# A change to a kernel

A Trainium2 kernel in raw Bass. Each change is traced through the code before it is run; then its result is given, and at the end why.

## The inputs

From the reference program:

~~~python
kernel_name = 'mk_perceiver_d2_seqx_r8_75a08e'
~~~

The reference program's inputs, by name, type and shape:

~~~text
x: float32 [8, 32, 256]
ctx_2048: float32 [8, 512, 256]
mask_BxS2_bk0: bool [8, 512]
L0_xattn_ln_w: float32 [256]
L0_xattn_ln_b: float32 [256]
L0_xattn_wq: float32 [2048, 256]
L0_xattn_wq_scale: float32 []
L0_xattn_q_in_scale: float32 [256]
L0_xattn_wqx: float32 [2048, 256]
L0_xattn_wqx_scale: float32 []
L0_xattn_qx_in_scale: float32 [256]
L0_xattn_wk: float32 [1024, 256]
L0_xattn_wk_scale: float32 []
L0_xattn_k_in_scale: float32 [256]
L0_xattn_wv: float32 [1024, 256]
L0_xattn_wv_scale: float32 []
L0_xattn_v_in_scale: float32 [256]
L0_xattn_w_kv_x: float32 [2048, 256]
L0_xattn_qln_w: float32 [128]
L0_xattn_qln_b: float32 [128]
L0_xattn_kln_w: float32 [128]
L0_xattn_kln_b: float32 [128]
L0_xattn_qxln_w: float32 [128]
L0_xattn_qxln_b: float32 [128]
L0_xattn_kxln_w: float32 [128]
L0_xattn_kxln_b: float32 [128]
L0_xattn_wproj: float32 [256, 4096]
L0_xattn_proj_w_scale: float32 []
L0_xattn_proj_in_scale: float32 []
L0_xattn_proj_smooth: float32 [4096]
L0_attn_Wxproj: float32 [129, 256]
L0_attn_Winproj: float32 [64, 256]
L0_attn_Woutproj: float32 [256, 64]
L0_attn_conv_w: float32 [256, 1, 4]
L0_attn_conv_b: float32 [256]
L0_attn_A_log: float32 [64]
L0_attn_D: float32 [256]
L0_ffn_Wr: float32 [256, 8]
L0_ffn_Wg: float32 [8, 256, 256]
L0_ffn_Wu: float32 [8, 256, 256]
L0_ffn_Wd: float32 [8, 256, 256]
L1_attn_Wq: float32 [256, 256]
L1_attn_Wk: float32 [256, 64]
L1_attn_Wv: float32 [256, 64]
L1_attn_Wo: float32 [256, 256]
L1_ffn_lut: float32 [16]
L1_ffn_gate_idx: int32 [688, 256]
L1_ffn_up_idx: int32 [688, 256]
L1_ffn_down_idx: int32 [256, 688]
~~~

## The kernel

This version passes the check below. Parts that the changes do not touch are left out, as marked.

~~~python
from contextlib import ExitStack
import concourse.bass as bass
from concourse import mybir
fp32 = mybir.dt.float32
fp32r = mybir.dt.float32r
bf16 = mybir.dt.bfloat16
u16 = mybir.dt.uint16
u8 = mybir.dt.uint8
i32 = mybir.dt.int32
ALU = mybir.AluOpType
ACT = mybir.ActivationFunctionType
AX = mybir.AxisListType.X
DS = bass.DynSlice
B, S, C, NK = 8, 32, 256, 512
T = B * S
TT, CT, KT = T // 128, C // 128, NK // 128
G, HPG, D = 8, 2, 128
NH = G * HPG
NCH = 6
VARIANT = [0, 0, 1, 3, 3, 2]
SCALED = [0, 1, 3, 2]
EPS = 1e-5
SSM = 64
NE = 8
INTER, IPAD = 688, 768
IT = IPAD // 128
LUTN = 16
# ... lines 28 to 72 left out
    at, done = {}, []
# ... lines 74 to 89 left out
RING_AT, RING_OWNER = {}, []
# ... lines 91 to 96 left out
def build(nc, io, out):
    ctx = ExitStack()
    with ctx:
# ... lines 100 to 102 left out
        def tensor(name, dtype):
            with ExitStack() as stack:
                if at[name]:
                    stack.enter_context(nc.sbuf_tensor(f"below_{name}_{dtype}", [128, at[name]], fp32))
                return stack.enter_context(nc.sbuf_tensor(f"{name}_{dtype}", [128, size[name]], dtype))
# ... lines 108 to 111 left out
        PS = ctx.enter_context(nc.psum_tensor("PS", [128, 4096], fp32))
        def sem(name):
            return ctx.enter_context(nc.semaphore(name))
        def buf(name, *dims, skip=0, dtype=fp32):
            n = 1
            for d in dims:
                n *= d
            wide = {fp32: 1, fp32r: 1, i32: 1, bf16: 2, u8: 4}[dtype]
            v = tensors[name, dtype if dtype == fp32r else fp32][:, skip:skip + -(-n // wide)]
            if dtype not in (fp32, fp32r):
                v = v.bitcast(dtype)
            if len(dims) == 2:
                return v.rearrange("p (a b) -> p a b", a=dims[0])
            if len(dims) == 3:
                return v.rearrange("p (a b c) -> p a b c", a=dims[0], b=dims[1])
            return v
        def bank(n, *dims):
            v = PS[:, n * 512:(n + 1) * 512]
            if len(dims) == 2:
                return v[:, 0:dims[0] * dims[1]].rearrange("p (a b) -> p a b", a=dims[0])
            if len(dims) == 3:
                return v[:, 0:dims[0] * dims[1] * dims[2]].rearrange("p (a b c) -> p a b c", a=dims[0], b=dims[1])
            return v
        consts, vec = buf("consts", NCONST), buf("vec", NVEC)
        def const(name):
            return consts[:, CONST[name]]
        def col(name, i=0):
            return vec[:, COL[name].start + i:COL[name].start + i + 1]
        ident, ones = const("ident"), const("ones")
# ... lines 141 to 148 left out
        st, mv = small(NH, 6), small(NH, 2)
        var, rs0, rs, nt = small(32), small(32), small(32), small(32)
        inv_scale, inv_smooth = small(4 * CT), small(2 * NH)
        amax, asum = small(32), small(32)
        ssq, krs0, krs = small(2, KT, G), small(KT, G), small(2, KT, G)
        kvar, knt, eps = small(KT, G), small(KT, G), small(1)
# ... lines 155 to 162 left out
        mixw, mixt = small(TT, NE), small(TT, NE)
        iota8, wide = small(TT, NE), small(128)
        attends = small(TT)
        assert _at[0] <= 936, _at
        x = buf("x", TT, C)
        h, hT = buf("h", TT, C), buf("hT", CT, T)
# ... lines 169 to 173 left out
        ln_var, ln_rstd, ln_done = sem("ln_var"), sem("ln_rstd"), sem("ln_done")
# ... lines 175 to 213 left out
        def newton(dve, step, r, r0, v, t):
            step(nc.vector.tensor_tensor(t, r0, r0, ALU.mult))
            step(nc.vector.scalar_tensor_tensor(t, t, -0.5, v, ALU.mult, ALU.mult))
            step(nc.vector.scalar_tensor_tensor(r, t, 1.5, r0, ALU.add, ALU.mult))
# ... lines 218 to 228 left out
        def act_rstd(act, step, n, k, src=None, scale=1.0):
            act.wait_ge(ln_var, k + 1)
            step(nc.scalar.activation(rs0[:, 0:n], mv[:, 0:n, 1] if src is None else src, ACT.Ln, scale=scale, bias=eps))
            nc.scalar.activation(rs0[:, 0:n], rs0[:, 0:n], ACT.Exp, scale=-0.5).then_inc(ln_rstd, 1)
# ... lines 233 to 255 left out
        RAW_SLOT = {0: 0, 1: 1, 2: 0, 3: 1, 4: 0}
# ... lines 257 to 279 left out
        lutw = buf("lutw", 3, CT * IPAD)
# ... lines 281 to 292 left out
        def keep_clock(n, nb):
            for _ in range(n):
                nc.tensor.matmul(bank(nb), busy[:, 0:128], busy, start=True, stop=True)
# ... lines 296 to 485 left out
            def step(b, k, prev=True, more=True, next_context=True):
                if more:
                    split_A(act, b + 1)
                if b:
                    for m in range(3):
                        leaf(act, b - 1, m)
                if prev:
                    inverse(b - 1)
                if next_context:
                    split_context(b + 2, k)
                if more:
                    for t in range(KT):
                        squares(b + 1, 1 - k, t)
                    key_rstd(b + 1, 1 - k)
                exponentials(b, k)
# ... lines 501 to 533 left out
        LUT_STEPS = 6
        def leaf(act, k, m):
            if k == 0:
                act.wait_ge(bits_ready, m + 1)
            elif k == 1:
                act.wait_ge(lut_term, m + 1)
            else:
                act.wait_ge(lut_added[m], 16 * (k - 1))
            nc.scalar.activation(lutt[:, m, :], low_bit[:, m, :], ACT.Identity, scale=lut_gap[:, k:k + 1],
                                 bias=col("lut", 2 * k)).then_inc(lut_leaf, 1)
        def term(dve, k, m):
            dve.wait_ge(lut_leaf, 3 * k + m + 1)
            nc.vector.scalar_tensor_tensor(lutt[:, m, :] if k else lutw[:, m, :], idx[:, m, :], float(2 * k),
                                           lutt[:, m, :], ALU.is_equal, ALU.mult).then_inc(lut_term, 1)
# ... lines 548 to 566 left out
        def loop_dve(dve, self_step, quantize_core):
# ... lines 568 to 676 left out
            def read_values(p, hf):
                dve.wait_ge(v_full, 2 * p + hf + 1)
                src = bank(3 if hf else 7, 8, 64)
# ... lines 680 to 682 left out
            def quantize_values(p, hf):
# ... lines 684 to 686 left out
                dst = catx[:, heads, DS(2 * S * p, 2 * S)]
# ... lines 688 to 744 left out
        keysT_all, keys_all = buf("keysT", CT, B, NK), buf("keys", B, KT, C)
        o_ = [0]
        def ssm(*dims):
# ... lines 748 to 755 left out
        sx, sy, sz, su, sa = (ssm(T)[0:SSM, :] for _ in range(5))
        wr = buf("ssmw", CT, NE, skip=4 * CT * SSM + C)
        assert o_[0] <= 2 * 2 * CT * T, o_
        wgu = [buf(name, 2, CT * C, skip=2 * k * CT * C) for name in ("gu_a", "gu_b") for k in range(2)]
        wdn = buf("down", NE, CT * C)
        wgu_lo = [buf(name, 2, CT * C, skip=2 * k * CT * C, dtype=fp32r) for name in ("gu_a", "gu_b") for k in range(2)]
        wgu_hi = [buf("gu_hi", 2, CT * C, skip=2 * k * CT * C, dtype=fp32r) for k in range(2)]
# ... lines 763 to 769 stand in the diff
        mask_u8 = buf("maskraw", TT, NK, dtype=u8)
        mask_raw = buf("maskraw", TT, NK // 4, dtype=i32)
        pr = buf("probs", TT, NK)
        pT = buf("probs", TT, KT * 128, skip=TT * NK)
        r_ = [0]
        def rot(*dims):
# ... lines 776 to 781 left out
        wq_r, wk_r, wv_r, wo_r = rot(CT, 512), rot(2 * CT, 128), rot(CT, 256), rot(2, C)
        qr = buf("rotact", 4, T)
        kr, kt2 = buf("rotact", T, skip=2048), buf("rotact", T, skip=2304)
        vr = buf("rotact", TT, 256, skip=2560)
        rs_ = buf("probs", 32, 32)
        rp_ = buf("rotact", 32, 32, skip=3072)
        oT = buf("probs", 2, T, skip=1024)
        sgf, hm = buf("ffn", IT, T), buf("ffn", IT, T, skip=IT * T)
        ld_w = {n: sem("ld_" + n) for n in ("ssm", "keysT", "keys", "mask", "rot")}
        ld_e, ld_down = [sem(f"ld_experts{n}") for n in range(4)], sem("ld_down")
        x_ready, turned, hT_ready, diag_d, hpad_zero = (sem(n) for n in (
# ... lines 793 to 795 left out
        route_full, gap_ready, gap_exp, gu_full, silu_ready, act_ready, down_full, moe_added = (sem(n) for n in (
            "route_full", "gap_ready", "gap_exp", "gu_full", "silu_ready", "act_ready", "down_full", "moe_added"))
        mask_ready, sc_full, sc_shift, sc_exp, pt_full, pt_ready, read_full = (sem(n) for n in (
            "mask_ready", "sc_full", "sc_shift", "sc_exp", "pt_full", "pt_ready", "read_full"))
        qkv_full, rot_ready, v_ready, rsc_full, rsc_shift, rsc_exp, rp_ready, rmix_full, oT_ready, wo_full = (
            sem(n) for n in ("qkv_full", "rot_ready", "v_ready", "rsc_full", "rsc_shift", "rsc_exp", "rp_ready",
                             "rmix_full", "oT_ready", "wo_full"))
# ... lines 803 to 809 stand in the diff
            sp.dma_start(w_ssmo, io["ssm_out"]).then_inc(ld_w["ssm"], 16)
            sp.dma_start(wr, io["router"]).then_inc(ld_w["ssm"], 16)
            sp.wait_ge(kx_full, 64)
            for e in range(4):
                sp.dma_start(wgu[e], io["gate_up"][e]).then_inc(ld_e[e], 16)
            sp.wait_ge(st_full, 32)
            sp.dma_start(wdn, io["down"]).then_inc(ld_down, 16)
            sp.wait_ge(loop_over, 3)
            for j in range(TT):
                for b4 in range(4):
                    sp.dma_start(mask_raw[32 * b4:32 * b4 + 32, j, :],
                                 io["mask"][4 * j + b4:4 * j + b4 + 1, :].broadcast_to([32, NK // 4])).then_inc(ld_w["mask"], 16)
            sp.wait_ge(proj_out, 2)
            for b in range(B):
                sp.dma_start(keysT_all[:, :, b, :], io["ctxT"][b]).then_inc(ld_w["keysT"], 16)
            for b in range(4):
                sp.dma_start(keys_all[:, b, :, :], io["ctx"][b]).then_inc(ld_w["keys"], 16)
            for e in range(4, NE):
# ... lines 828 to 834 stand in the diff
            sp.dma_start(wo_r, io["wo_rot"]).then_inc(ld_w["rot"], 16)
            for j in range(TT):
                sp.wait_ge(x_ready, XC["ffn"] + j)
                sp.dma_start(out[:, j, :], x[:, j, :]).then_inc(stored, 16)
            sp.wait_ge(stored, 16 * TT)
        def tail_pe(pe):
            def turn_norm(k, banks):
                for j in range(TT):
                    pe.wait_ge(ln_done, 2 * k + j)
                    for c in range(CT):
                        last = nc.tensor.transpose(bank(banks[j], CT, 128)[:, c, :], h[:, j, c * 128:c * 128 + 128], ident)
                    last.then_inc(turned, 1)
            keep_clock(14, 7)
            turn_norm(1, (1, 6))
            pe.wait_ge(ld_w["ssm"], 48)
            pe.wait_ge(hT_ready, 1)
# ... lines 851 to 873 left out
            keep_clock(11, 6)
            turn_norm(2, (6, 3))
            pe.wait_ge(hT_ready, 2)
            o = bank(7, TT, NE)
            for j in range(TT):
                for c in range(CT):
# ... lines 880 to 1022 stand in the diff
                last = nc.scalar.activation(diagD[:, c, :], ident, ACT.Copy, scale=col("ssm_d", c))
            last.then_inc(diag_d, 1)
            act_rstd(act, step, TT, 7)
            step(nc.scalar.activation(negA[0:SSM, :], col("a_log")[0:SSM, :], ACT.Exp))
            step(nc.scalar.activation(negA[0:SSM, :], negA[0:SSM, :], ACT.Copy, scale=-1.0))
# ... lines 1028 to 1030 left out
            nc.scalar.activation(sy, sy, ACT.Ln, bias=ones[0:SSM, 0:1]).then_inc(soft_out, 1)
            act.wait_ge(soft_in, 1)
            nc.scalar.activation(sa, sx, ACT.Exp, scale=negA[0:SSM, :]).then_inc(decay, 1)
            def hi_of_experts(e):
                act.wait_ge(ld_e[e % 4], 16 * (e // 4 + 1))
                if e > 1:
                    act.wait_ge(gu_full, 2 * e - 2)
                nc.scalar.activation(wgu_hi[e % 2], wgu[e % 4], ACT.Copy).then_inc(gu_hi_ready, 1)
            hi_of_experts(0)
            hi_of_experts(1)
            act_rstd(act, step, TT, 8)
            act.wait_ge(hT_ready, 2)
# ... lines 1043 to 1084 stand in the diff
            pool.wait_ge(gu_full, 3)
            step(nc.gpsimd.tensor_copy(mask, mask_u8))
            nc.gpsimd.tensor_scalar(negm, mask, -1.0, 1e30, ALU.add, ALU.mult).then_inc(mask_ready, 1)
            add_terms(pool, LUT_STEPS)
            add_terms(pool, LUT_STEPS + 1)
        def tail_dve(dve, step):
            def norm(k):
                dve.wait_ge(x_ready, k)
                stats(dve, step, TT, [x[:, j, :] for j in range(TT)], 6 + k)
                for j in range(TT):
                    nc.vector.tensor_scalar(h[:, j, :], x[:, j, :], mv[:, j, 0:1], rs[:, j:j + 1],
                                            ALU.subtract, ALU.mult).then_inc(ln_done, 1)
            def read_turned(k, banks):
                for j in range(TT):
                    dve.wait_ge(turned, 2 * k - 1 + j)
                    last = nc.vector.tensor_copy(hT[:, :, j * 128:j * 128 + 128], bank(banks[j], CT, 128))
                last.then_inc(hT_ready, 1)
# ... lines 1102 to 1136 left out
            dve.wait_ge(decay, 1)
            step(nc.vector.memset(sa.rearrange("p (b s) -> p b s", b=B)[:, :, 0:1], 0.0))
            step(nc.vector.tensor_tensor_scan(sy, sa, su, 0.0, ALU.mult, ALU.add))
            nc.vector.tensor_tensor(sz, sy, bank(2)[0:SSM, T:2 * T], ALU.mult).then_inc(hm_ready, 1)
            def lo_of_experts(e):
# ... lines 1142 to 1154 stand in the diff
            step(nc.vector.tensor_copy(logit, bank(7, TT, NE)))
            def over(a):
                return a.unsqueeze(2).broadcast_to([128, TT, NE])
            for k in range(2):
                step(nc.vector.tensor_reduce(top[:, k, :], logit, AX, ALU.max))
                step(nc.vector.tensor_tensor(eq, logit, over(top[:, k, :]), ALU.is_equal))
                step(nc.vector.scalar_tensor_tensor(cand, eq, -float(NE), iota8, ALU.mult, ALU.add))
# ... lines 1162 to 1165 left out
            nc.vector.tensor_tensor(gate2[:, 1, :], top[:, 1, :], top[:, 0, :], ALU.subtract).then_inc(gap_ready, 1)
            dve.wait_ge(gap_exp, 1)
            step(nc.vector.tensor_scalar(gate2[:, 1, :], gate2[:, 0, :], 1.0, None, ALU.add))
            step(nc.vector.reciprocal(prob[:, 0, :], gate2[:, 1, :]))
            step(nc.vector.tensor_tensor(prob[:, 1, :], prob[:, 0, :], gate2[:, 0, :], ALU.mult))
# ... lines 1171 to 1276 stand in the diff
            sp.dma_start(x, io["x"]).then_inc(ld_x, 16)
            sp.dma_start(vec, io["vectors"]).then_inc(ld_const, 16)
            sp.dma_start(consts, io["consts"]).then_inc(ld_const, 16)
            sp.dma_start(wch[0], io["chunks"][0]).then_inc(ld_chunk[0], 16)
# ... lines 1281 to 1315 left out
        def _(pe):
# ... lines 1317 to 1366 left out
            def scores_core(n):
# ... lines 1368 to 1375 left out
                for g in range(4):
                    for j in range(TT):
                        for b4 in range(4):
                            q0, t0, c0 = 32 * b4, 128 * j + 32 * b4, (2 * g + j) * 64
# ... lines 1380 to 1382 left out
            def mix_core(n):
# ... lines 1384 to 1389 left out
                for g in range(4):
                    for j in range(TT):
                        for b4 in range(4):
                            q0, c0 = 32 * b4, (2 * g + j) * 64
# ... lines 1394 to 1417 left out
        def _(act):
# ... lines 1419 to 1426 left out
            def read_chunk(n, quarters=range(4)):
                for q in quarters:
# ... lines 1429 to 1436 left out
                    dst = v if n == 5 else raw[RAW_SLOT[n]]
                    nc.scalar.activation(dst[:, j, hf * 512:hf * 512 + 512], bank(q), ACT.Copy,
                                         scale=col("w_scale", VARIANT[n])).then_inc(proj_read, 1)
# ... lines 1440 to 1456 left out
            def read_turn(n, dst, w, b):
                for i in range(4):
                    act.wait_ge(ring_full, RING_AT[f"turn{n}"] + i + 1)
                    src = bank(4 + (RING_AT[f"turn{n}"] + i) % 4, 2, T)
# ... lines 1461 to 1663 left out
    cos, sin = np.cos(ang), np.sin(ang)
    sin = sin * np.where(d % 2 == 0, -1.0, 1.0)[:, None]
    mixed = np.where((np.arange(128) % 32 < 16)[:, None], cos, sin)
# ... lines 1667 to 1715 left out
~~~

## The check

Each version is built for the chip and then run in the instruction-level simulator with its race detector on. The run must end, and the outputs must be finite and agree with the reference within bounds. A version can fail by a data race, a semaphore race, a deadlock, NaN or inf, wrong values, a read of memory that it has not written, or a refusal by the build. The simulator fills memory that was never written with NaN and refuses most reads of bytes that still belong to an earlier tile.

## Change 1, to the kernel above

~~~diff
--- before.py
+++ after.py
@@ -763,7 +763,7 @@
         hT_hi, hT_lo = buf("hT_hi", CT, T, dtype=fp32r), buf("hT_lo", CT, T, dtype=fp32r)
         hT_hi_ready, hT_split, gu_hi_ready, gu_split = (sem(n) for n in (
             "hT_hi_ready", "hT_split", "gu_hi_ready", "gu_split"))
-        sg = [buf("moe", CT * T, skip=2 * k * CT * T) for k in range(2)]
+        sg = [buf("moe", CT, T, skip=2 * k * CT * T) for k in range(2)]
         am = [buf("moe", CT, T, skip=(2 * k + 1) * CT * T) for k in range(2)]
         mask = buf("mask", TT, NK)
         negm = buf("mask", TT, NK, skip=TT * NK)
@@ -803,7 +803,19 @@
         ffn_full, ffn_silu, ffn_ready, ffn_out, stored = (sem(n) for n in (
             "ffn_full", "ffn_silu", "ffn_ready", "ffn_out", "stored"))
         oT_ready_act, pt_ready_act = sem("oT_ready_act"), sem("pt_ready_act")
-        XC = {"proj": 1, "ssm": 2, "moe": 3, "read": 4, "rot": 5, "ffn": 6}
+        XC = {"proj": 1, "ssm": 2, "moe": 3, "read": 5, "rot": 7, "ffn": 9}
+        ITEMS = [(e, (0, 1)) for e in range(NE - 2)] + [(e, (j,)) for j in range(TT) for e in (NE - 2, NE - 1)]
+        def tokens(halves):
+            return slice(128 * halves[0], 128 * halves[-1] + 128)
+        def same_place(n):
+            return n - 2 if n < 8 else n - 4
+        def gate_bank(n):
+            return {8: 6, 9: 0}.get(n, 2 * (n % 2))
+        TURNED = {(3, 0): 2, (3, 1): 3, (4, 0): 4, (4, 1): 5, (5, 0): 1, (5, 1): 5}
+        SCORED, PROBED, READ, KEYED, ASKED, VALUED = (6, 7), (0, 1), (2, 3), (6, 1), (7, 2), (0, 3)
+        MIXED, PROJECTED = ((0, 1, 2, 3), (4, 5, 6, 7)), (0, 4)
+        HIDDEN, SUMMED = ((2, 3, 6, 7), (0, 1, 4, 5)), (2, 3)
+        FFN_PARTS = ((0, 4), (4, 6))
         def tail_sync(sp):
             sp.wait_ge(st_full, 28)
             sp.dma_start(w_ssm, io["ssm_in"]).then_inc(ld_w["ssm"], 16)
@@ -828,7 +840,7 @@
                 sp.wait_ge(gu_full, 2 * (e - 4) + 2)
                 sp.dma_start(wgu[e - 4], io["gate_up"][e]).then_inc(ld_e[e - 4], 16)
                 sp.dma_start(keys_all[:, e, :, :], io["ctx"][e]).then_inc(ld_w["keys"], 16)
-            sp.wait_ge(x_ready, XC["moe"])
+            sp.wait_ge(x_ready, XC["moe"] + 1)
             sp.dma_start(wq_r, io["wq_rot"]).then_inc(ld_w["rot"], 16)
             sp.dma_start(wk_r.rearrange("p (a c) n -> p a c n", a=2), io["wk_rot"]).then_inc(ld_w["rot"], 16)
             sp.dma_start(wv_r, io["wv_rot"]).then_inc(ld_w["rot"], 16)
@@ -880,143 +892,176 @@
                     last = nc.tensor.matmul(o[:, j, :], hT[:, c, j * 128:j * 128 + 128], wr[:, c, :],
                                             start=c == 0, stop=c == CT - 1)
             last.then_inc(route_full, 1)
-            def gate_up(e, k):
+            def gate_up(n):
+                e, halves = ITEMS[n]
+                k, t = n % 2, tokens(halves)
                 pe.wait_ge(gu_split, e + 1)
-                if e > 1:
-                    pe.wait_ge(act_ready, e - 1)
+                if n > 1:
+                    pe.wait_ge(act_ready, 7 if n == 9 else n - 1)
                 for i in range(2):
-                    o = bank(2 * k + i, CT, T)
+                    o = bank(gate_bank(n) + i, CT, T)
                     for m in range(CT):
                         for c in range(CT):
                             w = slice(c * C + m * 128, c * C + m * 128 + 128)
-                            nc.tensor.matmul(o[:, m, :], wgu_hi[k][:, i, w], hT_hi[:, c, :], start=c == 0, stop=False)
-                            nc.tensor.matmul(o[:, m, :], wgu_hi[k][:, i, w], hT_lo[:, c, :], start=False, stop=False)
-                            last = nc.tensor.matmul(o[:, m, :], wgu_lo[e % 4][:, i, w], hT_hi[:, c, :],
+                            nc.tensor.matmul(o[:, m, t], wgu_hi[k][:, i, w], hT_hi[:, c, t], start=c == 0, stop=False)
+                            nc.tensor.matmul(o[:, m, t], wgu_hi[k][:, i, w], hT_lo[:, c, t], start=False, stop=False)
+                            last = nc.tensor.matmul(o[:, m, t], wgu_lo[e % 4][:, i, w], hT_hi[:, c, t],
                                                     start=False, stop=c == CT - 1)
                     last.then_inc(gu_full, 1)
-            def down(e, k):
-                pe.wait_ge(act_ready, e + 1)
-                if e:
-                    pe.wait_ge(moe_added, e)
+            def down(n):
+                e, halves = ITEMS[n]
+                k = n % 2
+                pe.wait_ge(act_ready, n + 1)
+                if n:
+                    pe.wait_ge(moe_added, n)
                 o = bank(4 + k, TT, C)
-                for j in range(TT):
+                for j in halves:
                     for m in range(CT):
                         last = nc.tensor.matmul(o[:, j, :], am[k][:, m, j * 128:j * 128 + 128],
                                                 wdn[:, e, m * C:(m + 1) * C], start=m == 0, stop=m == CT - 1)
                 last.then_inc(down_full, 1)
             pe.wait_ge(hT_split, 1)
-            gate_up(0, 0)
-            gate_up(1, 1)
+            gate_up(0)
+            gate_up(1)
             pe.wait_ge(ld_down, 16)
-            down(0, 0)
-            for e in range(2, NE):
-                gate_up(e, e % 2)
-                down(e - 1, (e - 1) % 2)
-            down(7, 1)
-            keep_clock(20, 6)
-            turn_norm(3, (6, 3))
-            pe.wait_ge(hT_ready, 3)
-            pe.wait_ge(ld_w["keysT"], 16 * B)
-            for j in range(TT):
+            down(0)
+            for n in range(2, 7):
+                gate_up(n)
+                down(n - 1)
+            gate_up(7)
+            gate_up(8)
+            down(6)
+            gate_up(9)
+            down(7)
+            down(8)
+            down(9)
+            def turn_half(k, j):
+                pe.wait_ge(ln_done, 2 * k + j)
+                for c in range(CT):
+                    last = nc.tensor.transpose(bank(TURNED[k, j], CT, 128)[:, c, :], h[:, j, c * 128:c * 128 + 128], ident)
+                last.then_inc(turned, 1)
+            def read_scores(j):
+                pe.wait_ge(hT_ready, 3 + j)
                 for c in range(CT):
                     for b in range(4 * j, 4 * j + 4):
                         q0 = 32 * (b % 4)
-                        last = nc.tensor.matmul(bank(j)[q0:q0 + 32, :], hT[:, c, b * S:b * S + S], keysT_all[:, c, b, :],
+                        last = nc.tensor.matmul(bank(SCORED[j])[q0:q0 + 32, :], hT[:, c, b * S:b * S + S], keysT_all[:, c, b, :],
                                                 start=c == 0, stop=c == CT - 1, skip_group_check=True)
                 last.then_inc(sc_full, 1)
-            pe.wait_ge(ld_w["keys"], 16 * B)
-            for j in range(TT):
+            def turn_probs(j):
                 pe.wait_ge(sc_exp, j + 1)
                 for t in range(KT):
-                    last = nc.tensor.transpose(bank(2 + j, KT, 128)[:, t, :], pr[:, j, t * 128:t * 128 + 128], ident)
+                    last = nc.tensor.transpose(bank(PROBED[j], KT, 128)[:, t, :], pr[:, j, t * 128:t * 128 + 128], ident)
                 last.then_inc(pt_full, 1)
-            for j in range(TT):
-                pe.wait_ge(pt_ready_act if j else pt_ready, 1)
+            def read_mix(j):
+                pe.wait_ge(pt_ready_act, j + 1)
                 for t in range(KT):
                     for b in range(4 * j, 4 * j + 4):
                         q0 = 32 * (b % 4)
-                        last = nc.tensor.matmul(bank(4 + j)[q0:q0 + 32, 0:C], pT[:, j, t * 128 + q0:t * 128 + q0 + 32],
+                        last = nc.tensor.matmul(bank(READ[j])[q0:q0 + 32, 0:C], pT[:, j, t * 128 + q0:t * 128 + q0 + 32],
                                                 keys_all[:, b, t, :], start=t == 0, stop=t == KT - 1,
                                                 skip_group_check=True)
-            last.then_inc(read_full, 1)
-            keep_clock(16, 6)
-            turn_norm(4, (6, 7))
-            pe.wait_ge(hT_ready, 4)
-            pe.wait_ge(ld_w["rot"], 64)
-            for i in range(3):
-                o = bank(i, 2, T)
+                last.then_inc(read_full, 1)
+            turn_half(3, 0)
+            pe.wait_ge(ld_w["keysT"], 16 * B)
+            read_scores(0)
+            turn_half(3, 1)
+            read_scores(1)
+            turn_probs(0)
+            pe.wait_ge(ld_w["keys"], 16 * B)
+            pe.wait_ge(moe_added, 11)
+            read_mix(0)
+            turn_probs(1)
+            read_mix(1)
+            def rotary_inputs(j):
+                t = slice(128 * j, 128 * j + 128)
+                pe.wait_ge(hT_ready, 5 + j)
                 for a in range(2):
                     for c in range(CT):
-                        w = wk_r[:, a * CT + c, :] if i == 0 else wq_r[:, c, (2 * i + a - 2) * 128:(2 * i + a - 1) * 128]
-                        last = nc.tensor.matmul(o[:, a, :], w, hT[:, c, :], start=c == 0, stop=c == CT - 1)
+                        last = nc.tensor.matmul(bank(KEYED[j], 4, 128)[:, a, :], wk_r[:, a * CT + c, :], hT[:, c, t],
+                                                start=c == 0, stop=c == CT - 1)
                 last.then_inc(qkv_full, 1)
-            o = bank(5, TT, 256)
-            for j in range(TT):
+                for a in range(4):
+                    for c in range(CT):
+                        last = nc.tensor.matmul(bank(ASKED[j], 4, 128)[:, a, :], wq_r[:, c, a * 128:(a + 1) * 128],
+                                                hT[:, c, t], start=c == 0, stop=c == CT - 1)
+                last.then_inc(qkv_full, 1)
                 for c in range(CT):
-                    last = nc.tensor.matmul(o[:, j, :], hT[:, c, j * 128:j * 128 + 128], wv_r[:, c, :],
+                    last = nc.tensor.matmul(bank(VALUED[j])[:, 0:256], hT[:, c, t], wv_r[:, c, :],
                                             start=c == 0, stop=c == CT - 1)
-            last.then_inc(qkv_full, 1)
-            pe.wait_ge(rot_ready, 1)
-            for g in range(4):
-                for b in range(B):
-                    q0 = 32 * (b % 4)
-                    last = nc.tensor.matmul(bank(g)[q0:q0 + 32, (b // 4) * 128:(b // 4) * 128 + 128],
-                                            kr[32 * g:32 * g + 32, b * S:b * S + S],
-                                            qr[32 * g:32 * g + 32, :, b * S:b * S + S], start=True, stop=True)
-                if g % 2:
-                    last.then_inc(rsc_full, 1)
-            pe.wait_ge(v_ready, 1)
-            keep_clock(28, 6)
-            rpv = rs_.rearrange("p (g j h a) q -> p g j a h q", g=4, j=TT, h=2)
-            for half in range(2):
-                pe.wait_ge(rp_ready, half + 1)
+                last.then_inc(qkv_full, 1)
+            def rotary_scores(j):
+                pe.wait_ge(rot_ready, j + 1)
+                if j:
+                    pe.wait_ge(rsc_shift, 1)
+                for g in range(4):
+                    for b in range(4 * j, 4 * j + 4):
+                        q0 = 32 * (b % 4)
+                        last = nc.tensor.matmul(bank(4 + g)[q0:q0 + 32, 0:128],
+                                                kr[32 * g:32 * g + 32, b * S:b * S + S],
+                                                qr[32 * g:32 * g + 32, :, b * S:b * S + S], start=True, stop=True)
+                last.then_inc(rsc_full, 1)
+            def rotary_mix(j):
+                rpv = rs_.rearrange("p (j g h a) q -> p g j a h q", g=4, j=TT, h=2)
+                pe.wait_ge(v_ready, TT)
+                pe.wait_ge(rp_ready, j + 1)
                 for b4 in range(4):
                     q0 = 32 * b4
-                    for j in range(TT):
-                        for g in (2 * half, 2 * half + 1):
-                            for a in range(2):
-                                last = nc.tensor.matmul(bank(4 + b4)[32 * g:32 * g + 32, j * 64:j * 64 + 64],
-                                                        vr[q0:q0 + 32, j, 128 * a + 32 * g:128 * a + 32 * g + 32],
-                                                        rpv[q0:q0 + 32, g, j, a], start=a == 0, stop=a == 1)
-            last.then_inc(rmix_full, 1)
-            pe.wait_ge(oT_ready, 1)
-            pe.wait_ge(oT_ready_act, 1)
-            o = bank(0, TT, C)
-            for j in range(TT):
+                    for g in range(4):
+                        for a in range(2):
+                            last = nc.tensor.matmul(bank(MIXED[j][b4])[32 * g:32 * g + 32, 0:64],
+                                                    vr[q0:q0 + 32, j, 128 * a + 32 * g:128 * a + 32 * g + 32],
+                                                    rpv[q0:q0 + 32, g, j, a], start=a == 0, stop=a == 1)
+                last.then_inc(rmix_full, 1)
+            def rotary_out(j):
+                pe.wait_ge(oT_ready_act, j + 1)
                 for h2 in range(2):
-                    last = nc.tensor.matmul(o[:, j, :], oT[:, h2, j * 128:j * 128 + 128], wo_r[:, h2, :],
+                    last = nc.tensor.matmul(bank(PROJECTED[j])[:, 0:C], oT[:, h2, j * 128:j * 128 + 128], wo_r[:, h2, :],
                                             start=h2 == 0, stop=h2 == 1)
-            last.then_inc(wo_full, 1)
-            keep_clock(14, 6)
-            turn_norm(5, (6, 7))
-            pe.wait_ge(hT_ready, 5)
+                last.then_inc(wo_full, 1)
+            turn_half(4, 0)
+            pe.wait_ge(sc_shift, 2)
+            pe.wait_ge(ld_w["rot"], 64)
+            rotary_inputs(0)
+            turn_half(4, 1)
+            rotary_scores(0)
+            rotary_inputs(1)
+            rotary_scores(1)
+            keep_clock(7, 1)
+            rotary_mix(0)
+            rotary_out(0)
+            keep_clock(7, 2)
+            rotary_mix(1)
+            def ffn_in(j):
+                t = slice(128 * j, 128 * j + 128)
+                pe.wait_ge(hT_ready, 7 + j)
+                for p, (i0, i1) in enumerate(FFN_PARTS):
+                    for m in range(2):
+                        o = bank(HIDDEN[j][2 * p + m], 4, 128)
+                        for i in range(i0, i1):
+                            for c in range(CT):
+                                w0 = c * IPAD + i * 128
+                                last = nc.tensor.matmul(o[:, i - i0, :], lutw[:, m, w0:w0 + 128], hT[:, c, t],
+                                                        start=c == 0, stop=c == CT - 1)
+                        last.then_inc(ffn_full, 1)
+            def ffn_down(j):
+                for i in range(IT):
+                    if i in (0, 4):
+                        pe.wait_ge(ffn_ready, 2 * j + i // 4 + 1)
+                    last = nc.tensor.matmul(bank(SUMMED[j])[:, 0:C], hm[:, i, j * 128:j * 128 + 128],
+                                            lutw[:, 2, i * C:(i + 1) * C], start=i == 0, stop=i == IT - 1)
+                last.then_inc(ffn_out, 1)
+            turn_half(5, 0)
+            rotary_out(1)
+            pe.wait_ge(rsc_shift, 2)
             for m in range(2):
                 pe.wait_ge(lut_added[m], 16 * (LUTN // 2 - 1))
-            for i in range(IT // 2):
-                for m in range(2):
-                    o = bank(2 * i + m, 2, T)
-                    for a in range(2):
-                        for c in range(CT):
-                            w0 = c * IPAD + (2 * i + a) * 128
-                            last = nc.tensor.matmul(o[:, a, :], lutw[:, m, w0:w0 + 128], hT[:, c, :],
-                                                    start=c == 0, stop=c == CT - 1)
-                    last.then_inc(ffn_full, 1)
+            ffn_in(0)
+            turn_half(5, 1)
+            ffn_in(1)
             pe.wait_ge(lut_added[2], 16 * (LUTN // 2 - 1))
-            for j in range(TT):
-                o = bank(6 + j, TT, C)
-                for i in range(IT):
-                    if j == 0 and i % 2 == 0:
-                        pe.wait_ge(ffn_ready, i // 2 + 1)
-                    last = nc.tensor.matmul(o[:, j, :], hm[:, i, j * 128:j * 128 + 128],
-                                            lutw[:, 2, i * C:(i + 1) * C], start=i == 0, stop=i == IT - 1)
-                last.then_inc(ffn_out, 1)
-        def turn_heads(copy, quadrants, done):
-            for b4 in quadrants:
-                src = bank(4 + b4, TT, 2, S)
-                dst = oT.rearrange("p a (j q) -> p j a q", j=TT)[:, :, :, 32 * b4:32 * b4 + 32]
-                for j in range(TT):
-                    last = copy(dst[:, j], src[:, j])
-            last.then_inc(done, 1)
+            ffn_down(0)
+            ffn_down(1)
         def tail_act(act, step):
             act.wait_ge(loop_over, 3)
             for c in range(CT):
@@ -1043,42 +1088,66 @@
             nc.scalar.activation(hT_hi, hT, ACT.Copy).then_inc(hT_hi_ready, 1)
             act.wait_ge(gap_ready, 1)
             nc.scalar.activation(gate2[:, 0, :], gate2[:, 1, :], ACT.Exp).then_inc(gap_exp, 1)
-            def silu(e, k):
-                act.wait_ge(gu_full, 2 * e + 1)
-                if e > 1:
-                    act.wait_ge(act_ready, e - 1)
-                nc.scalar.activation(sg[k], bank(2 * k), ACT.Silu).then_inc(silu_ready, 1)
+            def silu(n):
+                k, t = n % 2, tokens(ITEMS[n][1])
+                act.wait_ge(gu_full, 2 * n + 1)
+                if n > 1:
+                    act.wait_ge(act_ready, same_place(n) + 1)
+                nc.scalar.activation(sg[k][:, :, t], bank(gate_bank(n), CT, T)[:, :, t], ACT.Silu).then_inc(silu_ready, 1)
             nc.scalar.preload_act_table(ACT.Silu)
-            silu(0, 0)
-            hi_of_experts(2)
-            for e in range(1, NE):
-                silu(e, e % 2)
-                if e + 2 < NE:
-                    hi_of_experts(e + 2)
-                if 4 <= e <= 6:
-                    leaf(act, LUTN // 2 - 1, e - 4)
+            for n in range(len(ITEMS)):
+                silu(n)
+                if n + 2 < NE:
+                    hi_of_experts(n + 2)
+                if 4 <= n <= 6:
+                    leaf(act, LUTN // 2 - 1, n - 4)
             nc.scalar.preload_act_table_set("natural_log_exp_and_others")
-            act_rstd(act, step, TT, 9)
-            for j in range(TT):
+            def half_rstd(k, j):
+                act.wait_ge(ln_var, 2 * k + 4 + j)
+                step(nc.scalar.activation(rs0[:, j:j + 1], mv[:, j, 1:2], ACT.Ln, bias=eps))
+                nc.scalar.activation(rs0[:, j:j + 1], rs0[:, j:j + 1], ACT.Exp, scale=-0.5).then_inc(ln_rstd, 1)
+            def read_exponentials(j):
                 act.wait_ge(sc_shift, j + 1)
                 nc.scalar.activation(pr[:, j, :], pr[:, j, :], ACT.Exp, bias=amax[:, j:j + 1],
                                      accum_out=asum[:, j:j + 1]).then_inc(sc_exp, 1)
-            act.wait_ge(pt_full, 2)
-            nc.scalar.activation(pT[:, 1, :], bank(3), ACT.Copy).then_inc(pt_ready_act, 1)
-            act_rstd(act, step, TT, 10)
-            act.wait_ge(qkv_full, 4)
-            nc.scalar.activation(vr, bank(5, TT, 256), ACT.Copy).then_inc(v_ready, 1)
-            for half in range(2):
-                act.wait_ge(rsc_shift, half + 1)
-                r = rs_[:, 16 * half:16 * half + 16, :]
+            def copy_probs(j):
+                act.wait_ge(pt_full, j + 1)
+                nc.scalar.activation(pT[:, j, :], bank(PROBED[j]), ACT.Copy).then_inc(pt_ready_act, 1)
+            def copy_values(j):
+                act.wait_ge(qkv_full, 3 * j + 3)
+                nc.scalar.activation(vr[:, j, :], bank(VALUED[j])[:, 0:256], ACT.Copy).then_inc(v_ready, 1)
+            def rotary_exponentials(j):
+                act.wait_ge(rsc_shift, j + 1)
+                r = rs_[:, 16 * j:16 * j + 16, :]
                 nc.scalar.activation(r, r, ACT.Exp, scale=0.25).then_inc(rsc_exp, 1)
-            act.wait_ge(rmix_full, 1)
-            turn_heads(nc.scalar.copy, (2, 3), oT_ready_act)
-            act_rstd(act, step, TT, 11)
+            def turn_heads(j):
+                act.wait_ge(rmix_full, j + 1)
+                for b4 in range(4):
+                    last = nc.scalar.copy(oT[:, :, 128 * j + 32 * b4:128 * j + 32 * b4 + 32], bank(MIXED[j][b4], 8, 2, S)[:, 0])
+                last.then_inc(oT_ready_act, 1)
+            half_rstd(3, 0)
+            half_rstd(3, 1)
+            read_exponentials(0)
+            copy_probs(0)
+            read_exponentials(1)
+            copy_probs(1)
+            half_rstd(4, 0)
+            half_rstd(4, 1)
+            copy_values(0)
+            rotary_exponentials(0)
+            copy_values(1)
+            rotary_exponentials(1)
+            turn_heads(0)
+            half_rstd(5, 0)
+            turn_heads(1)
+            half_rstd(5, 1)
             nc.scalar.preload_act_table(ACT.Silu)
-            for i in range(IT // 2):
-                act.wait_ge(ffn_full, 2 * i + 1)
-                nc.scalar.activation(sgf[:, 2 * i:2 * i + 2, :], bank(2 * i, 2, T), ACT.Silu).then_inc(ffn_silu, 1)
+            for j in range(TT):
+                t = slice(128 * j, 128 * j + 128)
+                for p, (i0, i1) in enumerate(FFN_PARTS):
+                    act.wait_ge(ffn_full, 4 * j + 2 * p + 1)
+                    nc.scalar.activation(sgf[:, i0:i1, t], bank(HIDDEN[j][2 * p], 4, 128)[:, 0:i1 - i0, :], ACT.Silu)\
+                        .then_inc(ffn_silu, 1)
         def tail_pool(pool, step):
             pool.wait_ge(ld_w["mask"], 16 * B)
             pool.wait_ge(proj_out, 2)
@@ -1142,13 +1211,13 @@
                 dve.wait_ge(gu_hi_ready, e + 1)
                 nc.vector.tensor_tensor(wgu_lo[e % 4], wgu[e % 4], wgu_hi[e % 2], ALU.subtract).then_inc(gu_split, 1)
             lo_of_experts(0)
-            lo_of_experts(1)
             dve.wait_ge(ssm_out_full, 1)
             nc.vector.tensor_tensor(x, x, bank(5, TT, C), ALU.add).then_inc(x_ready, 1)
             norm(2)
             read_turned(2, (6, 3))
             dve.wait_ge(hT_hi_ready, 1)
             nc.vector.tensor_tensor(hT_lo, hT, hT_hi, ALU.subtract).then_inc(hT_split, 1)
+            lo_of_experts(1)
             dve.wait_ge(route_full, 1)
             iota = const("iota")[:, 0:NE].unsqueeze(1).broadcast_to([128, TT, NE])
             step(nc.vector.tensor_scalar(iota8, iota, float(NE), None, ALU.add))
@@ -1171,106 +1240,170 @@
             step(nc.vector.tensor_tensor(mixw, oh[0], over(prob[:, 0, :]), ALU.mult))
             step(nc.vector.tensor_tensor(mixt, oh[1], over(prob[:, 1, :]), ALU.mult))
             nc.vector.tensor_tensor(mixw, mixw, mixt, ALU.add).then_inc(moe_added, 1)
-            def activate(e, k):
-                dve.wait_ge(silu_ready, e + 1)
-                step(nc.vector.tensor_scalar(sg[k], sg[k], 7.0, -7.0, ALU.min, ALU.max))
-                dve.wait_ge(gu_full, 2 * e + 2)
-                if e > 1:
-                    dve.wait_ge(down_full, e - 1)
-                nc.vector.tensor_tensor(am[k], sg[k].rearrange("p (m t) -> p m t", m=CT), bank(2 * k + 1, CT, T),
-                                        ALU.mult).then_inc(act_ready, 1)
-            def add_expert(e, k):
-                dve.wait_ge(down_full, e + 1)
-                dve.wait_ge(moe_added, e + 1)
+            def activate(n):
+                k, t = n % 2, tokens(ITEMS[n][1])
+                dve.wait_ge(silu_ready, n + 1)
+                step(nc.vector.tensor_scalar(sg[k][:, :, t], sg[k][:, :, t], 7.0, -7.0, ALU.min, ALU.max))
+                dve.wait_ge(gu_full, 2 * n + 2)
+                if n > 1:
+                    dve.wait_ge(down_full, same_place(n) + 1)
+                nc.vector.tensor_tensor(am[k][:, :, t], sg[k][:, :, t], bank(gate_bank(n) + 1, CT, T)[:, :, t], ALU.mult)\
+                    .then_inc(act_ready, 1)
+            def add_expert(n):
+                e, halves = ITEMS[n]
+                k = n % 2
+                dve.wait_ge(down_full, n + 1)
+                dve.wait_ge(moe_added, n + 1)
                 o = bank(4 + k, TT, C)
-                for j in range(TT):
-                    last = nc.vector.scalar_tensor_tensor(x[:, j, :], o[:, j, :],
-                                                          mixw[:, j, e:e + 1],
-                                                          x[:, j, :], ALU.mult, ALU.add)
+                for j in halves:
+                    last = nc.vector.scalar_tensor_tensor(x[:, j, :], o[:, j, :], mixw[:, j, e:e + 1], x[:, j, :],
+                                                          ALU.mult, ALU.add)
                 last.then_inc(moe_added, 1)
-            activate(0, 0)
+            def half_stats(k, j):
+                dve.wait_ge(x_ready, 2 * k - 3 + j)
+                step(nc.vector.bn_stats(st[:, j, :], x[:, j, :]))
+                nc.vector.bn_aggr(mv[:, j, :], st[:, j, :]).then_inc(ln_var, 1)
+                dve.wait_ge(ln_var, 2 * k + 4 + j)
+                step(nc.vector.tensor_scalar(var[:, j:j + 1], mv[:, j, 1:2], EPS, None, ALU.add))
+            def half_normal(k, j):
+                dve.wait_ge(ln_rstd, 2 * k + 4 + j)
+                newton(dve, step, rs[:, j:j + 1], rs0[:, j:j + 1], var[:, j:j + 1], nt[:, j:j + 1])
+                nc.vector.tensor_scalar(h[:, j, :], x[:, j, :], mv[:, j, 0:1], rs[:, j:j + 1], ALU.subtract, ALU.mult)\
+                    .then_inc(ln_done, 1)
+            def read_half(k, j):
+                dve.wait_ge(turned, 2 * k - 1 + j)
+                nc.vector.tensor_copy(hT[:, :, 128 * j:128 * j + 128], bank(TURNED[k, j], CT, 128)).then_inc(hT_ready, 1)
+            def lut_end(m):
+                term(dve, LUT_STEPS + 1, m)
+            activate(0)
             lo_of_experts(2)
-            activate(1, 1)
+            activate(1)
             lo_of_experts(3)
-            add_expert(0, 0)
-            for e in range(2, NE):
-                activate(e, e % 2)
-                if e + 2 < NE:
-                    lo_of_experts(e + 2)
-                add_expert(e - 1, (e - 1) % 2)
-                if e < 5:
-                    term(dve, LUT_STEPS, e - 2)
-                if e == 4:
+            add_expert(0)
+            for n in range(2, 7):
+                activate(n)
+                if n + 2 < NE:
+                    lo_of_experts(n + 2)
+                add_expert(n - 1)
+                if n < 5:
+                    term(dve, LUT_STEPS, n - 2)
+                else:
+                    lut_end(n - 5)
+                if n == 4:
                     dve.wait_ge(mask_ready, 1)
                     step(nc.vector.tensor_reduce(attends, mask, AX, ALU.max))
-            add_expert(7, 1)
+            activate(7)
+            activate(8)
+            add_expert(6)
+            activate(9)
+            add_expert(7)
             dve.wait_ge(moe_added, 9)
             nc.vector.memset(nt[:, 29:30], 0.0).then_inc(x_ready, 1)
-            norm(3)
-            read_turned(3, (6, 3))
-            for j in range(TT):
+            half_stats(3, 0)
+            add_expert(8)
+            half_normal(3, 0)
+            add_expert(9)
+            dve.wait_ge(moe_added, 11)
+            nc.vector.memset(nt[:, 29:30], 0.0).then_inc(x_ready, 1)
+            read_half(3, 0)
+            half_stats(3, 1)
+            half_normal(3, 1)
+            def masked_scores(j):
                 dve.wait_ge(sc_full, j + 1)
-                step(nc.vector.scalar_tensor_tensor(pr[:, j, :], bank(j), C ** -0.5, negm[:, j, :], ALU.mult, ALU.add))
+                step(nc.vector.scalar_tensor_tensor(pr[:, j, :], bank(SCORED[j]), C ** -0.5, negm[:, j, :], ALU.mult, ALU.add))
+            def read_maxima(j):
                 nc.vector.tensor_reduce(amax[:, j:j + 1], pr[:, j, :], AX, ALU.max, negate=True).then_inc(sc_shift, 1)
-            dve.wait_ge(pt_full, 1)
-            nc.vector.tensor_copy(pT[:, 0, :], bank(2)).then_inc(pt_ready, 1)
-            dve.wait_ge(sc_exp, 2)
-            step(nc.vector.reciprocal(asum[:, 0:TT], asum[:, 0:TT]))
-            step(nc.vector.tensor_tensor(asum[:, 0:TT], asum[:, 0:TT], attends, ALU.mult))
-            for m in range(2):
-                term(dve, LUT_STEPS + 1, m)
-            dve.wait_ge(read_full, 1)
-            for j in range(TT):
-                last = nc.vector.scalar_tensor_tensor(x[:, j, :], bank(4 + j)[:, 0:C], asum[:, j:j + 1], x[:, j, :],
-                                                      ALU.mult, ALU.add)
-            last.then_inc(x_ready, 1)
-            norm(4)
-            read_turned(4, (6, 7))
-            def turned_by(name, n):
-                return const(name).unsqueeze(1).broadcast_to([128, n * B, S])
-            for i in range(3):
-                dve.wait_ge(qkv_full, i + 1)
-                if i == 0:
-                    k1, k2 = (v.rearrange("p (b s) -> p b s", b=B) for v in (kr, kt2))
-                    o = bank(0, 2 * B, S)
-                    nc.vector.tensor_tensor(k1, o[:, 0:B, :], turned_by("cos", 1), ALU.mult)
-                    step(nc.vector.tensor_tensor(k2, o[:, B:2 * B, :], turned_by("sin", 1), ALU.mult))
-                    nc.vector.tensor_tensor(kr, kr, kt2, ALU.add)
-                else:
-                    q = qr[:, 2 * i - 2:2 * i, :].rearrange("p a (b s) -> p (a b) s", b=B)
-                    last = nc.vector.tensor_tensor(q, bank(i, 2 * B, S), turned_by("mixed", 2), ALU.mult)
-            last.then_inc(rot_ready, 1)
-            for half in range(2):
-                dve.wait_ge(rsc_full, half + 1)
-                m = slice(16 * half, 16 * half + 16)
-                src = PS[:, 1024 * half:1024 * half + 1024].rearrange("p (g q) -> p g q", g=2)[:, :, 0:256]
-                step(nc.vector.transpose(rs_[:, m, :].rearrange("p (g a) q -> p g (a q)", g=2), src))
+            def read_weights(j):
+                dve.wait_ge(sc_exp, j + 1)
+                step(nc.vector.reciprocal(asum[:, j:j + 1], asum[:, j:j + 1]))
+                step(nc.vector.tensor_tensor(asum[:, j:j + 1], asum[:, j:j + 1], attends[:, j:j + 1], ALU.mult))
+            def add_read(j):
+                dve.wait_ge(read_full, j + 1)
+                nc.vector.scalar_tensor_tensor(x[:, j, :], bank(READ[j])[:, 0:C], asum[:, j:j + 1], x[:, j, :],
+                                               ALU.mult, ALU.add).then_inc(x_ready, 1)
+            masked_scores(0)
+            read_half(3, 1)
+            read_maxima(0)
+            masked_scores(1)
+            read_maxima(1)
+            read_weights(0)
+            lut_end(2)
+            add_read(0)
+            half_stats(4, 0)
+            read_weights(1)
+            half_normal(4, 0)
+            read_half(4, 0)
+            add_read(1)
+            half_stats(4, 1)
+            half_normal(4, 1)
+            def rotate_keys(j):
+                t = slice(128 * j, 128 * j + 128)
+                dve.wait_ge(qkv_full, 3 * j + 1)
+                k1, k2 = (v[:, t].rearrange("p (b s) -> p b s", b=4) for v in (kr, kt2))
+                o1, o2 = (bank(KEYED[j], 4, 4, S)[:, a] for a in range(2))
+                cos, sin = (const(name).unsqueeze(1).broadcast_to([128, 4, S]) for name in ("cos", "sin"))
+                nc.vector.tensor_tensor(k1, o1, cos, ALU.mult)
+                step(nc.vector.tensor_tensor(k2, o2, sin, ALU.mult))
+                nc.vector.tensor_tensor(kr[:, t], kr[:, t], kt2[:, t], ALU.add)
+            def rotate_queries(j):
+                t = slice(128 * j, 128 * j + 128)
+                mixed = const("mixed").unsqueeze(1).broadcast_to([128, 4, S])
+                dve.wait_ge(qkv_full, 3 * j + 2)
+                for a in range(4):
+                    last = nc.vector.tensor_tensor(qr[:, a, t].rearrange("p (b s) -> p b s", b=4),
+                                                   bank(ASKED[j], 4, 4, S)[:, a], mixed, ALU.mult)
+                last.then_inc(rot_ready, 1)
+            def rotary_shift(j):
+                m = slice(16 * j, 16 * j + 16)
+                dve.wait_ge(rsc_full, j + 1)
+                src = PS[:, 2048:4096].rearrange("p (g q) -> p g q", g=4)[:, :, 0:128]
+                step(nc.vector.transpose(rs_[:, m, :].rearrange("p (g a) q -> p g (a q)", g=4), src))
                 step(nc.vector.tensor_reduce(amax[:, m], rs_[:, m, :], AX, ALU.max))
                 nc.vector.tensor_tensor(rs_[:, m, :], rs_[:, m, :], amax[:, m].unsqueeze(2).broadcast_to([128, 16, 32]),
                                         ALU.subtract).then_inc(rsc_shift, 1)
-            for half in range(2):
-                m = slice(16 * half, 16 * half + 16)
-                dve.wait_ge(rsc_exp, half + 1)
+            def rotary_sums(j):
+                m = slice(16 * j, 16 * j + 16)
+                dve.wait_ge(rsc_exp, j + 1)
                 step(nc.vector.tensor_reduce(asum[:, m], rs_[:, m, :], AX, ALU.add))
                 step(nc.vector.reciprocal(asum[:, m], asum[:, m]))
+            def rotary_weights(j):
+                m = slice(16 * j, 16 * j + 16)
                 step(nc.vector.tensor_tensor(rp_[:, m, :], rs_[:, m, :], asum[:, m].unsqueeze(2)
                                              .broadcast_to([128, 16, 32]), ALU.mult))
                 nc.vector.transpose(rs_[:, m, :], rp_[:, m, :]).then_inc(rp_ready, 1)
-            dve.wait_ge(rmix_full, 1)
-            turn_heads(nc.vector.tensor_copy, (0, 1), oT_ready)
-            term(dve, LUT_STEPS + 1, 2)
-            dve.wait_ge(wo_full, 1)
-            nc.vector.tensor_tensor(x, x, bank(0, TT, C), ALU.add).then_inc(x_ready, 1)
-            norm(5)
-            read_turned(5, (6, 7))
-            for i in range(IT // 2):
-                dve.wait_ge(ffn_silu, i + 1)
-                dve.wait_ge(ffn_full, 2 * i + 2)
-                nc.vector.tensor_tensor(hm[:, 2 * i:2 * i + 2, :], sgf[:, 2 * i:2 * i + 2, :], bank(2 * i + 1, 2, T),
-                                        ALU.mult).then_inc(ffn_ready, 1)
+            def add_rotary(j):
+                dve.wait_ge(wo_full, j + 1)
+                nc.vector.tensor_tensor(x[:, j, :], x[:, j, :], bank(PROJECTED[j])[:, 0:C], ALU.add).then_inc(x_ready, 1)
+            rotate_keys(0)
+            read_half(4, 1)
+            rotate_queries(0)
+            rotary_shift(0)
+            rotate_keys(1)
+            rotate_queries(1)
+            rotary_sums(0)
+            rotary_weights(0)
+            rotary_shift(1)
+            add_rotary(0)
+            half_stats(5, 0)
+            rotary_sums(1)
+            half_normal(5, 0)
+            rotary_weights(1)
+            read_half(5, 0)
+            add_rotary(1)
+            half_stats(5, 1)
+            half_normal(5, 1)
+            read_half(5, 1)
+            for j in range(TT):
+                t = slice(128 * j, 128 * j + 128)
+                for p, (i0, i1) in enumerate(FFN_PARTS):
+                    dve.wait_ge(ffn_silu, 2 * j + p + 1)
+                    dve.wait_ge(ffn_full, 4 * j + 2 * p + 2)
+                    nc.vector.tensor_tensor(hm[:, i0:i1, t], sgf[:, i0:i1, t],
+                                            bank(HIDDEN[j][2 * p + 1], 4, 128)[:, 0:i1 - i0, :], ALU.mult)\
+                        .then_inc(ffn_ready, 1)
             for j in range(TT):
                 dve.wait_ge(ffn_out, j + 1)
-                nc.vector.tensor_tensor(x[:, j, :], x[:, j, :], bank(6 + j, TT, C)[:, j, :], ALU.add).then_inc(x_ready, 1)
+                nc.vector.tensor_tensor(x[:, j, :], x[:, j, :], bank(SUMMED[j])[:, 0:C], ALU.add).then_inc(x_ready, 1)
         block = ctx.enter_context(nc.Block())
         @block.sync
         def _(sp):
~~~

### Trace

1. Hunks in order.
   - `sg` becomes 3-D over the same bytes.
   - `XC` is renumbered, and the tables `ITEMS`, `gate_bank`, `same_place`, `TURNED`, `SCORED` and so on are added.
   - The rotary weight load now waits for `XC["moe"] + 1`.
   - PE: experts 6 and 7 are split by token half, and read, rotary and FFN run per half with new banks.
   - ACT: per-half silu, rstd, exponentials and copies. `turn_heads` is now only on ACT.
   - DVE: `lo_of_experts(1)` moves later. activate, add, norm, read, rotary and FFN run per half, and the `term` calls move.

2. Do the counters line up? `x_ready` is 2 after ssm. The two memsets give 3 and 4, `add_read` 5 and 6, `add_rotary` 7 and 8, and the final adds 9 and 10. `half_stats` waits for `2 * k - 3 + j`: 3,4 / 5,6 / 7,8. The stores wait for 9 and 10. `ln_var` and `ln_rstd` stand at 9 after norm 2 (`act_rstd(..., 8)` waits for 9), and `2 * k + 4 + j` gives 10 to 15. `turn_norm(2)` used `ln_done` 4 and 5, so the halves use 6 to 11. `turned` was used up to 4 and now runs 5 to 10. `hT_ready` was 2, and its waits are 3+j, 5+j and 7+j. All agree, and each of these semaphores gets its printed increments from one engine.

3. MoE weights. Items 0..5 are experts 0..5 on all tokens; 6 and 7 are experts 6 and 7 on half 0; 8 and 9 are the same experts on half 1. `wgu_hi[n % 2]` holds expert 6 for n=6,8 and expert 7 for n=7,9. `hi_of_experts(7)` waits for `gu_full` 12, which is items 0..5 done, and no later expert overwrites it. Reloads for e=4..7 wait for `gu_full` 2..8, which are the items that read those slots.

4. Could an MoE bank be rewritten while it is read? Items 0..7 alternate banks 0,1 and 2,3, and `act_ready` n-1 means that activate(n-2) is finished; activate itself follows the silu. Item 8 uses banks 6,7, whose norm and router contents were read before `act_ready` 7. Item 9 takes banks 0,1 from item 6, and its wait of 7 is activate(6). Closed by `7 if n == 9 else n - 1`.

5. `am` and `sg`. `same_place(8)` is 4: half 1 of slot 0 was last filled by item 4, since item 6 touched half 0 only. activate(8) waits for `down_full` 5, and silu(8) for `act_ready` 5. Item 9 likewise names item 5. Middle trip n=4: down(2) and activate(2), correct.

6. Down banks 4 and 5. down(n) waits for `moe_added` n. The mix weights give 1 and add_expert(n-2) makes it n, so the bank has been read. down(9) waits for 9, which is add_expert(7). Half 0 of x is complete at 9 and half 1 at 11, as the two memset waits require.

7. Can the order at the MoE end lock? DVE runs activate 7, activate 8, add 6, activate 9, add 7. PE runs gate 7, gate 8, down 6, gate 9, down 7, down 8, down 9. Activate(8) needs `gu_full` 18, before any down that waits for it. down(7) needs `act_ready` 8 and `moe_added` 7. down(8) needs add(6), which needs down(6). No cycle.

8. LUT. Act leaf 7 for m=0,1,2 comes after silu 4, 5, 6; DVE terms 6 come at n=2,3,4. `lut_end(0)` at n=5 and `lut_end(1)` at n=6 wait for leaves 22 and 23, issued one trip earlier on ACT. The order of `lut_term` increments is kept. The body of `add_terms` is left out. `lo_of_experts(1)` still precedes the wait for `route_full`, and `gate_up(1)` waits for `gu_split` 2; `hi_of_experts(1)` does not depend on it.

9. Read banks. The turns use banks 2 and 3, free once down(7) saw `act_ready` 8. Scores use 6 and 7, after `act_ready` 9. Probabilities use 0 and 1, after `act_ready` 10. `read_mix` reuses 2 and 3 after `hT_ready` 3 and 4. pT comes wholly from ACT under `pt_ready_act`, so dropping `pt_ready` loses no wait. `masked_scores` has a step before `read_maxima`, even with `read_half(3, 1)` between.

10. Rotary inputs. Banks 6 and 7 need `sc_shift` 2, which PE waits for. Bank 0 was copied under `pt_ready_act` 1, bank 1 under 2. Banks 2 and 3 were read by `add_read`, which precedes `ln_done` 8 and 9 through the stats and normalisation. Turn banks 4 and 5 are free after `moe_added` 11.

11. `rotary_scores(0)` writes banks 4 to 7. Is bank 5, read by `read_half(4, 1)`, ordered? That copy precedes `rotate_queries(0)` on DVE, whose last instruction raises `rot_ready`; the Trainium skill states that the VectorE queue is strict FIFO, with the next op held for the pipeline flush. PE has moreover seen `hT_ready` 5 for bank 4, and rotates cover 6 and 7. `rotary_scores(1)` adds `rsc_shift` 1. Row group g goes to its own bank, so different row tiles do not access the same PSUM bank at the same time, which the skill's PSUM page rules out.

12. Layout: the new bank order stores rs_ as (j g head), and `rpv` is rearranged from `(j g h a)`. All 128 partitions by 128 columns of each bank are written before the transpose, so no stale PSUM enters.

13. Mix. MIXED[0] uses 0 to 3: `v_ready` 2 frees 0 and 3, and `rot_ready` 2 frees 1 and 2. The clock-keeping writes hit 1 and then 2, with no reader outstanding: the second follows `oT_ready_act` 1. MIXED[1] uses 4 to 7 after `rp_ready` 2, which follows `rotary_shift(1)`. Row tiles are again in separate banks. `turn_heads` reads columns 0:64 as (2, S), the columns written.

14. Aliases: rs_ lies over pr, whose readers finished before `read_full` 2, waited for on DVE. oT lies over pT, written only after `rmix_full`, behind both reads on PE. Cross-name placement is left out; sgf begins after `ffn_full`, behind `rotary_out(1)` on PE, so the rotary operands are spent by then.

15. Deadlock in rotary: ACT does `rotary_exponentials(1)` before `turn_heads(0)`. It needs `rotary_shift(1)`, which DVE issues before `add_rotary(0)`. PE's `rotary_mix(1)` needs `rotary_weights(1)`, ahead of `read_half(5, 0)` on DVE. Then `turn_half(5, 0)` and `rotary_out(1)` follow, with `turn_heads(1)` after `half_rstd(5, 0)`. It progresses.

16. FFN. Banks 2,3,6,7 are free by `oT_ready_act` 2. For half 1, banks 0 and 4 were read by `add_rotary`, and 1 and 5 by `read_half`, all before `hT_ready` 8. hT half 1 is overwritten only after `turned` 10, behind `rotary_inputs(1)`. Counts `4 * j + 2 * p + 1` and `+ 2` match the four increments per half. `ffn_down` uses 2 and 3 after `ffn_ready` 1, when both were read; `ffn_ready` 1..4 match its waits.

17. Weighing: every bank and counter traced closes. The riskiest new access is `rotary_scores(0)` overwriting bank 5 just after `read_half(4, 1)`; `pe.wait_ge(rot_ready, j + 1)` closes it through DVE order. Unseen buffer placement remains a small risk. The forecast is a pass.

Verdict before the run: it passes the check (chance of passing: 86 in 100).

### Result

The version passed the check. It also gave the right result on a Trainium2 chip.

## Why change 1 passed

A near version failed with a data race:

~~~text
PsumBankConflict: PSUM bank conflict (core 0): PE WRITE(PS) and the earlier Activation READ(PS) both use PSUM bank 3, partitions 0-31, and nothing orders them: the earlier instruction is Activation instruction #529 and engine PE is only synchronized with Activation instructions through #528.
Prior Instruction I-3148 : ACT Activation wait:S[qkv_full]>=6 out=[dt.float32@rotact_dt.float32_set+2816:[[4096, 128], [1, 256]]] in=[dt.float32@PS_set+1536:[[4096, 128], [1, 256]], 0, 1, 0] func=ActivationFunctionType.Copy  update:S[v_ready]++1
[cut]
~~~

From that version to this one:

~~~diff
--- before.py
+++ after.py
@@ -1004,5 +1004,5 @@
             def rotary_mix(j):
                 rpv = rs_.rearrange("p (j g h a) q -> p g j a h q", g=4, j=TT, h=2)
-                pe.wait_ge(v_ready, j + 1)
+                pe.wait_ge(v_ready, TT)
                 pe.wait_ge(rp_ready, j + 1)
                 for b4 in range(4):
~~~

The easiest place to break is the first rotary mix. `rotary_mix(0)` writes banks 0 to 3 (`MIXED[0]`), while `VALUED` is `(0, 3)`: bank 3 holds the value projection of half 1, which ACT reads in `copy_values(1)`. ACT issues that copy after `rotary_exponentials(0)`. `rp_ready` 1 rests on `rsc_exp` 1, so it orders PE only behind that exponential. `rot_ready` 2 covers DVE's reads of banks 1 and 2. Only `pe.wait_ge(v_ready, TT)`, a wait for 2, puts the bank 3 read before the write.

The near version waited `j + 1`, so 1 for half 0, which is only `copy_values(0)`. Its message fits: the ACT read is at `PS_set+1536`, and 1536 / 512 is bank 3; it waits for `qkv_full` 6 = 3·1+3; it writes offset 2816 = 2560+256, which is `vr[:, 1, :]`. Instruction #528 is likely `rotary_exponentials(0)`. The PE write on partitions 0-31 is likely the `g = 0`, `b4 = 3` product.

The rule, that two engines touching one bank and quadrant must be ordered, is in the message and also in the Trainium skill on PSUM, which reports a hardware error for such a collision. The near version on a chip: not run.

The trace in hindsight. Step 13 decided it: "`v_ready` 2 frees 0 and 3" is, for bank 3, the ordering that the near version lacked (bank 0 was already free at `v_ready` 1), and the recount holds. Step 17 named another access, bank 5 in `rotary_scores(0)`, as riskiest; that one is closed through `rot_ready`, as step 11 shows, but the near version broke at bank 3. Step 14 left cross-name placement open and step 8 the body of `add_terms`, both in left-out lines; the pass settles them for the simulator's run, and the chip result was right as well.

To carry over. When a stage is split into halves and PSUM banks are reassigned, check for each bank of a first-half write whether a second-half operand still sits there, and that the wait counts that reader on its own engine or rests on a wait that does.
